# A change to a kernel

A Trainium2 kernel in Tile for eight cores. Each change is traced through the code before it is run; then its result is given, and at the end why.

## The inputs

From the reference program:

~~~python
kernel_name = 'mk_xattn_ffn_d1_seqx_r8_068f8f'
~~~

The reference program's inputs, by name, type and shape, before any split over the cores:

~~~text
x: bfloat16 [8, 128, 512]
ctx_4096: bfloat16 [8, 128, 512]
L0_xattn_Wq: bfloat16 [512, 4096]
L0_xattn_Wk: bfloat16 [512, 512]
L0_xattn_Wv: bfloat16 [512, 512]
L0_xattn_Wo: bfloat16 [4096, 512]
L0_ffn_w_gate: bfloat16 [1376, 512]
L0_ffn_w_up: bfloat16 [1376, 512]
L0_ffn_w_down: bfloat16 [512, 1376]
~~~

## The kernel

This version passes the check below.

~~~python
from concourse import mybir
from concourse.libnrt import PhysicalAddress
from concourse.masks import make_identity
from concourse.replica_groups import get_dma_mask_from_physical, logical_to_physical_core_id
F32 = mybir.dt.float32
BF16 = mybir.dt.bfloat16
U16 = mybir.dt.uint16
I32 = mybir.dt.int32
I16 = mybir.dt.int16
ALU = mybir.AluOpType
ACTF = mybir.ActivationFunctionType
AX = mybir.AxisListType
H = 512
I_ALL = 1376
IS = I_ALL // 8
NCH = 11
ISP = IS + 4
IW = NCH * 128
WGU = 4 * 2 * ISP
WDC = NCH * 64
QMAX = 65535.0
MAGIC = 12582912.0
EPS = 1e-5
ATT_SCALE = 1.0 / (128.0 ** 0.5)
def input_shard_spec():
    ax = ("core_a", "core_b", "hbm")
    return {
        "x": (ax, None, None),
        "ctx_4096": (ax, None, None),
        "L0_ffn_w_gate": (ax, None),
        "L0_ffn_w_up": (ax, None),
        "L0_ffn_w_down": (ax, None),
    }
def kernel(tc, ins, outs):
    nc = tc.nc
    groups = [list(range(8))]
    out = outs[0]
    with (
        tc.sbuf_pool(name="const", bufs=1) as cst,
        tc.sbuf_pool(name="big", bufs=1) as big,
    ):
        wsend = big.tile([128, WGU], BF16, name="wsend")
        wdsend = big.tile([128, WDC], BF16, name="wdsend")
        wall = big.tile([128, 8, WGU], BF16, name="wall")
        wdall = big.tile([128, 8, WDC], BF16, name="wdall")
        rx = [big.tile([n, 9, 1], F32, name=f"rx{i}") for i, n in enumerate((2, 2, 6))]
        osend = [big.tile([128, H // 2], BF16, name=f"osend{i}") for i in range(2)]
        oall = [big.tile([128, 7, H // 2], BF16, name=f"oall{i}") for i in range(2)]
        xt = big.tile([128, H], BF16, name="xt")
        ct = big.tile([128, H], BF16, name="ct")
        wk = big.tile([128, 4, 512], BF16, name="wk")
        wv = big.tile([128, 4, 512], BF16, name="wv")
        wq = [big.tile([128, 4, 1024], BF16, name=f"wq{g}") for g in range(4)]
        wo = [big.tile([128, 8, 512], BF16, name=f"wo{g}") for g in range(4)]
        wgu_n = big.tile([128, 3, 512], BF16, name="wgu_n")
        wd_n = big.tile([128, 704], BF16, name="wd_n")
        wz = big.tile([128, 256], BF16, name="wz")
        nc.vector.memset(wz[:], 0.0)
        nc.vector.memset(wgu_n[:, 2, :], 0.0)
        kview = ins["L0_xattn_Wk"][:, :].rearrange("(c p) n -> p c n", p=128)
        vview = ins["L0_xattn_Wv"][:, :].rearrange("(c p) n -> p c n", p=128)
        qview = ins["L0_xattn_Wq"][:, :].rearrange("(c p) n -> p c n", p=128)
        oview = ins["L0_xattn_Wo"][:, :].rearrange("(h p) n -> p h n", p=128)
        wg_d, wu_d, wd_d = ins["L0_ffn_w_gate"], ins["L0_ffn_w_up"], ins["L0_ffn_w_down"]
        nc.sync.dma_start(out=xt[:], in_=ins["x"][0])
        nc.scalar.dma_start(out=ct[:], in_=ins["ctx_4096"][0])
        nc.sync.dma_start(out=wk[:, :, 0:256], in_=kview[:, :, 0:256])
        nc.scalar.dma_start(out=wk[:, :, 256:512], in_=kview[:, :, 256:512])
        nc.sync.dma_start(out=wq[0][:, :, 0:512], in_=qview[:, :, 0:512])
        nc.sync.dma_start(out=wv[:], in_=vview)
        nc.sync.dma_start(out=wgu_n[:, 0, :], in_=wg_d[0:128, :])
        nc.sync.dma_start(out=wq[0][:, :, 512:1024], in_=qview[:, :, 512:1024])
        nc.sync.dma_start(out=wgu_n[:, 1, :], in_=wu_d[0:128, :])
        for g in range(3):
            for lo in (0, 512):
                nc.sync.dma_start(out=wq[g + 1][:, :, lo:lo + 512],
                                  in_=qview[:, :, (g + 1) * 1024 + lo:(g + 1) * 1024 + lo + 512])
            if g == 0:
                nc.sync.dma_start(out=wgu_n[0:44, 2, :], in_=wg_d[128:IS, :])
                nc.sync.dma_start(out=wgu_n[64:108, 2, :], in_=wu_d[128:IS, :])
            if g == 1:
                nc.sync.dma_start(out=wd_n[0:64, :], in_=wd_d[:, 0:704])
                nc.sync.dma_start(out=wd_n[64:128, :], in_=wd_d[:, I_ALL - 704:I_ALL])
            nc.sync.dma_start(out=wo[g][:], in_=oview[:, g * 8:g * 8 + 8, :])
        nc.sync.dma_start(out=wo[3][:], in_=oview[:, 24:32, :])
        identb = cst.tile([128, 128], BF16, name="identb")
        identf = cst.tile([128, 128], F32, name="identf")
        mask2 = cst.tile([2, 3], F32, name="mask2")
        mask6 = cst.tile([6, 6], F32, name="mask6")
        nhalf = cst.tile([128, 1], F32, name="nhalf")
        make_identity(nc, identb[:])
        make_identity(nc, identf[:])
        nc.gpsimd.memset(nhalf[:], -0.5)
        for r in rx:
            nc.vector.memset(r[:, 8, :], 0.0)
        def ln_stats(src, tag):
            st6 = cst.tile([128, 6], F32, name=f"st6{tag}")
            mv = cst.tile([128, 2], F32, name=f"mv{tag}")
            rstd = cst.tile([128, 1], F32, name=f"rstd{tag}")
            nc.vector.bn_stats(st6[:], src)
            nc.vector.bn_aggr(mv[:], st6[:])
            ve = cst.tile([128, 1], F32, name=f"ve{tag}")
            nc.vector.tensor_scalar(ve[:], mv[:, 1:2], EPS, None, ALU.add)
            nc.gpsimd.tensor_tensor(rstd[:], ve[:], nhalf[:], ALU.pow)
            return mv, rstd
        with tc.manual_schedule(), tc.collective(
            replica_groups=groups,
            sems=11,
            shared_outs=[wall[:], wdall[:], *(r[:, 0:8, :] for r in rx), *(o[:] for o in oall)],
        ) as cc:
            sem_w, sem_d, *sem_x = cc.sems
            sem_o = sem_x[3:9]
            with (
                tc.sbuf_pool(name="att", bufs=2) as att,
                tc.psum_pool(name="pacc", bufs=1) as pacc,
                tc.psum_pool(name="ptr", bufs=2) as ptr,
                tc.psum_pool(name="pmm", bufs=2) as pmm,
                tc.psum_pool(name="psc", bufs=2) as psc,
            ):
                hsT = big.tile([128, 4, 256], BF16, name="hsT")
                def warm_a(n):
                    wp = psc.tile([128, 2, 256], F32, name="ss")
                    for _ in range(n):
                        nc.tensor.matmul(wp[:, 0, :], lhsT=wz[:, 0:128], rhs=wz[:], start=True, stop=True)
                kT = big.tile([128, 4, 256], BF16, name="kT")
                vt = big.tile([128, 2, 512], BF16, name="vt")
                kps = [pmm.tile([128, 512], F32, name="mm") for _ in range(2)]
                def k_proj(t, heads):
                    for kvh in heads:
                        for c in range(4):
                            nc.tensor.matmul(
                                kps[t][:, kvh * 128:(kvh + 1) * 128],
                                lhsT=wk[:, c, kvh * 128:(kvh + 1) * 128],
                                rhs=hsT[:, c, t * 128:(t + 1) * 128], start=c == 0, stop=c == 3)
                warm_a(11)
                tps = ptr.tile([128, 8, 128], BF16, name="tps")
                for c in range(4):
                    nc.tensor.transpose(tps[:, c, :], ct[:, c * 128:(c + 1) * 128], identb[:])
                mv, rstd = ln_stats(xt[:], "a")
                nc.scalar.copy(hsT[:, :, 0:128], tps[:, 0:4, :])
                warm_a(3)
                xn = big.tile([128, H], BF16, name="xn")
                nc.vector.tensor_scalar(xn[:], xt[:], mv[:, 0:1], rstd[:], ALU.subtract, ALU.mult)
                k_proj(0, (0,))
                tps = ptr.tile([128, 8, 128], BF16, name="tps")
                for c in range(4):
                    nc.tensor.transpose(tps[:, c, :], xn[:, c * 128:(c + 1) * 128], identb[:])
                k_proj(0, (1, 2, 3))
                nc.vector.tensor_copy(hsT[:, :, 128:256], tps[:, 0:4, :])
                nc.scalar.copy(kT[:, :, 0:128], kps[0][:].rearrange("p (a b) -> p a b", a=4))
                k_proj(1, range(4))
                nc.scalar.copy(kT[:, :, 128:256], kps[1][:].rearrange("p (a b) -> p a b", a=4))
                nc.vector.memset(mask2[:, 0:1], 1.0 / QMAX)
                nc.vector.tensor_copy(mask2[:, 1:2], identf[0:2, 1:2])
                nc.vector.tensor_copy(mask2[:, 2:3], identf[0:2, 0:1])
                idp = identf[0:6, 0:6].rearrange("p (a b) -> p b a", b=2)
                nc.vector.tensor_copy(mask6[:, 3:6], idp[:, 1, :])
                nc.vector.tensor_tensor(mask6[:, 0:3], idp[:, 0, :], idp[:, 1, :], ALU.add)
                nc.vector.tensor_scalar(mask6[:, 0:3], mask6[:, 0:3], 1.0 / QMAX, None, ALU.mult)
                def v_proj(t, cr=range(4)):
                    if cr[0] == 0:
                        vps[t] = pmm.tile([128, 512], F32, name="mm")
                    for c in cr:
                        nc.tensor.matmul(vps[t][:], lhsT=hsT[:, c, t * 128:(t + 1) * 128],
                                         rhs=wv[:, c, :], start=c == 0, stop=c == 3)
                    if cr[-1] == 3:
                        nc.scalar.copy(vt[:, t, :], vps[t][:])
                vps = {}
                acc = [pacc.tile([128, 512], F32, name=f"acc{hf}")[:, 0:256] for hf in range(2)]
                for hf in range(2):
                    nc.tensor.matmul(acc[hf], lhsT=identb[:], rhs=xt[:, hf * 256:hf * 256 + 256],
                                     start=True, stop=False)
                def q_proj(i, defer=False):
                    qT = att.tile([128, 4, 128], BF16, name="qT", bufs=3)
                    g, b = divmod(i, 2)
                    ps = pmm.tile([128, 512], F32, name="mm")
                    p2 = ptr.tile([128, 8, 128], BF16, name="tps")[:].rearrange("p a b -> p (a b)").bitcast(F32) if i == 1 else ps[:]
                    for j in range(4):
                        hh = b * 4 + j
                        dst = p2 if j > 1 else ps[:]
                        for c in range(4):
                            nc.tensor.matmul(
                                dst[:, j * 128:(j + 1) * 128],
                                lhsT=wq[g][:, c, hh * 128:(hh + 1) * 128],
                                rhs=hsT[:, c, 128:256], start=c == 0, stop=c == 3)
                        if i == 1 and j % 2:
                            nc.vector.tensor_scalar(qT[:, j - 1:j + 1, :].rearrange("p a b -> p (a b)"),
                                                    dst[:, j * 128 - 128:j * 128 + 128], ATT_SCALE, None, ALU.mult)
                            if j == 1:
                                quant_am(1, 0, 4)
                    def evac():
                        if i in (2, 7):
                            nc.vector.tensor_scalar(qT[:].rearrange("p a b -> p (a b)"), ps[:], ATT_SCALE, None, ALU.mult)
                        elif i != 1:
                            nc.scalar.activation(qT[:].rearrange("p a b -> p (a b)"), ps[:], ACTF.Copy, scale=ATT_SCALE)
                    if defer:
                        return qT, evac
                    evac()
                    return qT
                def scores(i, qT, mid=None, half=None, ahalf=None):
                    g = i // 2
                    P = att.tile([128, 4, 256], BF16, name="P", bufs=3)
                    nm = att.tile([128, 4], F32, name="nm", bufs=3)
                    rs = att.tile([128, 4], F32, name="rs", bufs=3)
                    ri = att.tile([128, 4], F32, name="ri", bufs=3)
                    Pn = att.tile([128, 4, 256], BF16, name="Pn", bufs=3)
                    sss = []
                    for b in range(2):
                        ss = psc.tile([128, 2, 256], F32, name="ss")
                        sss.append(ss)
                        for j in range(2):
                            nc.tensor.matmul(ss[:, j, :], lhsT=qT[:, b * 2 + j, :], rhs=kT[:, g, :],
                                             start=True, stop=True)
                        nc.vector.tensor_reduce(nm[:, b * 2:b * 2 + 2], ss[:], AX.X, ALU.max, negate=True)
                        if half and b == 0:
                            half()
                    if mid:
                        mid()
                    for b in range(2):
                        if ahalf and b:
                            ahalf()
                        for j in range(2):
                            h = b * 2 + j
                            nc.scalar.activation(P[:, h, :], sss[b][:, j, :], ACTF.Exp,
                                                 bias=nm[:, h:h + 1], accum_out=rs[:, h:h + 1])
                    def fin(dve=(), act=(), parts=range(2), hook=None):
                        for b in parts:
                            nc.vector.reciprocal(ri[:, b * 2:b * 2 + 2], rs[:, b * 2:b * 2 + 2])
                            if hook and b:
                                hook()
                            for j in range(2):
                                h = b * 2 + j
                                if h in act:
                                    nc.scalar.activation(Pn[:, h, :], P[:, h, :], ACTF.Copy, scale=ri[:, h:h + 1])
                                    continue
                                eng = nc.vector if h in dve else nc.gpsimd
                                eng.tensor_scalar(Pn[:, h, :], P[:, h, :], ri[:, h:h + 1], 1.0,
                                                  ALU.mult, ALU.mult)
                        return Pn
                    return fin
                def flat(ap):
                    return ap.rearrange("p a b -> p (a b)")
                def p_tr(Pn, last=False, flip=0):
                    pT = att.tile([128, 2, 512], BF16, name="pT")
                    tps = ptr.tile([128, 8, 128], BF16, name="tps")
                    tp2 = ptr.tile([128, 8, 128], BF16, name="tps") if last else tps
                    for t in range(2):
                        dst = tp2 if t else tps
                        for j in range(4):
                            nc.tensor.transpose(dst[:, t * 4 + j, :], Pn[:, j, t * 128:(t + 1) * 128], identb[:])
                        if last:
                            (nc.scalar.copy if t ^ flip else nc.vector.tensor_copy)(
                                pT[:, t, :], flat(dst[:, t * 4:t * 4 + 4, :]))
                    if not last:
                        nc.vector.tensor_copy(flat(pT[:]), flat(tps[:]))
                    return pT
                def pv(i, pT, split=False, cp=nc.vector.tensor_copy):
                    g = i // 2
                    oT = att.tile([128, 4, 128], BF16, name="oT")
                    ps = pmm.tile([128, 512], F32, name="mm")
                    if not split:
                        for t in range(2):
                            nc.tensor.matmul(ps[:], lhsT=vt[:, t, g * 128:(g + 1) * 128], rhs=pT[:, t, :],
                                             start=t == 0, stop=t == 1)
                        cp(flat(oT[:]), ps[:])
                        return oT
                    ss = psc.tile([128, 2, 256], F32, name="ss")
                    for hf, dst in enumerate((ps[:, 0:256], ss[:, 0, :])):
                        for t in range(2):
                            nc.tensor.matmul(dst, lhsT=vt[:, t, g * 128:(g + 1) * 128],
                                             rhs=pT[:, t, hf * 256:hf * 256 + 256],
                                             start=t == 0, stop=t == 1)
                        (nc.scalar.copy if hf else nc.vector.tensor_copy)(flat(oT[:, 2 * hf:2 * hf + 2, :]), dst)
                    return oT
                def wo_mm(i, oT, heads=range(4)):
                    g, b = divmod(i, 2)
                    order = [(j, hf) for j in heads for hf in range(2)]
                    if i == 7:
                        order = [(j, hf) for hf in range(2) for j in heads]
                    for j, hf in order:
                        nc.tensor.matmul(acc[hf], lhsT=oT[:, j, :],
                                         rhs=wo[g][:, b * 4 + j, hf * 256:hf * 256 + 256],
                                         start=False, stop=i == 7 and j == 3)
                qw = {}
                def quant_1(k, lo, w):
                    src = (wgu_n[:].rearrange("p a b -> p (a b)") if k < 3 else wd_n[:])[:, lo:lo + w]
                    nb = w // 32
                    am = att.tile([128, nb], F32, name=f"am{k}", bufs=1)
                    sc = att.tile([128, nb], F32, name=f"sc{k}", bufs=1)
                    iv = att.tile([128, nb], F32, name=f"iv{k}", bufs=1)
                    qi = att.tile([128, w], I16, name=f"qi{k}", bufs=1)
                    wf = att.tile([128, w if k < 3 else 848], BF16, name=f"wf{k}", bufs=1)
                    if k == 3:
                        nc.gpsimd.memset(wf[:, 704:848], 0.0)
                        qw["d"] = wf
                        wf = wf[:, 0:704]
                    s3 = src.rearrange("p (n b) -> p n b", b=32)
                    qw[k] = (s3, sc, iv, qi, wf, nb, am)
                def quant_am(k, lo, hi):
                    s3, am = qw[k][0], qw[k][6]
                    nc.vector.tensor_reduce(am[:, lo:hi], s3[:, lo:hi, :], AX.X, ALU.max, apply_absolute_value=True)
                def quant_1b(k):
                    s3, sc, iv, qi, wf, nb, am = qw[k]
                    nc.vector.tensor_scalar(sc[:], am[:], 1.0 / 7.0, 1e-12, ALU.mult, ALU.max)
                def quant_1c(k):
                    s3, sc, iv, qi, wf, nb, am = qw[k]
                    nc.vector.reciprocal(iv[:], sc[:])
                def quant_2(k, eng):
                    s3, sc, iv, qi, wf, nb, _ = qw[k]
                    eng.tensor_tensor(qi[:].rearrange("p (n b) -> p n b", b=32), s3,
                                      iv[:].unsqueeze(2).broadcast_to([128, nb, 32]), ALU.mult)
                def quant_3(k, eng=nc.vector):
                    s3, sc, iv, qi, wf, nb, _ = qw[k]
                    eng.tensor_scalar(qi[:], qi[:], -8.0, 7.0, ALU.max, ALU.min)
                    nc.gpsimd.tensor_tensor(wf[:].rearrange("p (n b) -> p n b", b=32),
                                            qi[:].rearrange("p (n b) -> p n b", b=32),
                                            sc[:].unsqueeze(2).broadcast_to([128, nb, 32]), ALU.mult)
                d4 = wsend[:].rearrange("p (j c u k) -> p c u k j", j=16, c=4, u=2)
                wdp = att.tile([128, 12, 64], BF16, name="wdp", bufs=1)
                def wd_perm(eng):
                    wv4 = wdp[:].rearrange("p k (r j) -> p r k j", j=16)
                    for k0, nk in ((0, 10), (10, 2)):
                        src = qw["d"][:, 16 * k0:16 * k0 + 4 * IS].rearrange("p (r f) -> p r f", f=IS)
                        eng(wv4[:, :, k0:k0 + nk, :],
                            src[:, :, 0:nk * 16].rearrange("p r (k j) -> p r k j", j=16))
                def quant_b(k):
                    wf = qw[k][4]
                    tps = ptr.tile([128, 8, 128], BF16, name="tps")
                    if k < 3:
                        for c in range(4):
                            nc.tensor.transpose(tps[:, c, :], wf[:, c * 128:(c + 1) * 128], identb[:])
                        if k < 2:
                            nc.scalar.copy(d4[:, :, k, 0:8, :],
                                           tps[:, 0:4, :].rearrange("p c (k j) -> p c k j", j=16))
                        else:
                            for u in range(2):
                                nc.scalar.copy(d4[:, :, u, 8:11, :], tps[:, 0:4, u * 64:u * 64 + 48].rearrange(
                                    "p c (k j) -> p c k j", j=16))
                        return
                    tps2 = ptr.tile([128, 8, 128], BF16, name="tps")
                    wdf = wdp[:].rearrange("p k f -> p (k f)")
                    for k in range(NCH):
                        nc.tensor.transpose((tps2 if k > 7 else tps)[:, k % 8, :], wdf[:, k * 64:k * 64 + 128],
                                            identb[:])
                    return tps, tps2
                def wd_evac(tt):
                    d3 = wdsend[:].rearrange("p (k f) -> p k f", k=NCH)
                    for tp, k0, nk in ((tt[0], 0, 8), (tt[1], 8, 3)):
                        for lo in (0, 64):
                            nc.scalar.copy(d3[lo:lo + 64, k0:k0 + nk, :], tp[lo:lo + 64, 0:nk, lo:lo + 64])
                qTs, fin, Pn, oT = {}, {}, {}, None
                qTs[0] = q_proj(0)
                v_proj(0)
                quant_1(0, 0, 512)
                quant_am(0, 0, 16)
                quant_1b(0)
                quant_1c(0)
                quant_2(0, nc.gpsimd)
                quant_3(0, nc.gpsimd)
                fin[0] = scores(0, qTs[0])
                v_proj(1, range(2))
                quant_1(1, 512, 512)
                qTs[1] = q_proj(1)
                quant_am(1, 4, 16)
                v_proj(1, range(2, 4))
                Pn[0] = fin[0](act=(1, 3), dve=(0, 2), hook=lambda: quant_1b(1))
                def q_half():
                    quant_1c(1)
                    quant_2(1, nc.gpsimd)
                def q2():
                    qTs[2] = q_proj(2)
                fin[1] = scores(1, qTs[1], q2, q_half)
                for i in range(4):
                    if i == 0:
                        fin[1](parts=(0,))
                    pT = p_tr(Pn[i])
                    if i == 2:
                        quant_b(1)
                        quant_1(3, 0, 704)
                        quant_am(3, 0, 22)
                        quant_1b(3)
                    if i == 1:
                        quant_1(2, 1024, 512)
                        quant_am(2, 0, 16)
                        quant_1b(2)
                        quant_1c(2)
                    if i == 0:
                        Pn[1] = fin[1](parts=(1,), act=(3,), dve=(2,))
                        qTs[3], q3_evac = q_proj(3, True)
                    else:
                        Pn[i + 1] = fin[i + 1](act=(3,))
                        if i == 1:
                            quant_2(2, nc.gpsimd)
                        if i == 2:
                            quant_3(2)
                            quant_1c(3)
                        if i == 3:
                            quant_3(3)
                    if i == 1:
                        quant_b(0)
                    if oT is not None:
                        wo_mm(i - 1, oT)
                    if i == 3:
                        quant_b(2)
                        inc_g = cc.remote_dma_broadcast_einops(wall[:], wsend[:], remote_sem=sem_w,
                                                               repeat="R p f -> S p R f")
                    if i == 0:
                        def mid0():
                            qTs["o"] = pv(0, pT, cp=nc.scalar.copy)
                            q3_evac()
                        fin[2] = scores(2, qTs[2], mid0)
                        oT = qTs["o"]
                        quant_3(1)
                    else:
                        if i == 1:
                            late = []
                            oT = pv(i, pT, cp=lambda *a: late.append(a))
                        if i == 1:
                            def mid1():
                                qTs[4], qTs["e"] = q_proj(4, True)
                            fin[3] = scores(3, qTs[3], mid1, None, lambda: qTs["e"]())
                        else:
                            def half2():
                                qTs["o"] = pv(i, pT)
                            def mid2():
                                qTs[i + 3], qTs["e"] = q_proj(i + 3, True)
                            fin[i + 2] = scores(i + 2, qTs[i + 2], mid2, half2, lambda: qTs["e"]())
                            oT = qTs["o"]
                        if i == 1:
                            nc.vector.tensor_copy(*late[0])
                    if i == 2:
                        quant_2(3, nc.gpsimd)
                pT = p_tr(Pn[4])
                Pn[5] = fin[5]()
                wo_mm(3, oT)
                fin[6] = scores(6, qTs[6])
                oT = pv(4, pT)
                qTs[7] = q_proj(7)
                pT = p_tr(Pn[5], True)
                Pn[6] = fin[6](act=(1, 3))
                wo_mm(4, oT, range(2))
                fin[7] = scores(7, qTs[7])
                oT5 = pv(5, pT)
                pT = p_tr(Pn[6])
                wo_mm(4, oT, range(2, 4))
                wo_mm(5, oT5, range(2))
                Pn[7] = fin[7](dve=(1, 3), act=(2,))
                wd_perm(nc.gpsimd.tensor_copy)
                oT = pv(6, pT, True)
                wo_mm(5, oT5, range(2, 4))
                pT = p_tr(Pn[7], True, 1)
                wo_mm(6, oT, range(2))
                oT7 = pv(7, pT, True)
                wo_mm(6, oT, range(2, 4))
                wo_mm(7, oT7)
                wd_ps = quant_b(3)
                cc.wait_inc(sem_w, inc_g, acquire=[wall[:]])
                x1 = big.tile([128, H], F32, name="x1")
                xh = big.tile([128, H], BF16, name="xh")
                xj = [big.tile([128, H], BF16, name=f"xj{k}") for k in range(2)]
                st62 = cst.tile([128, 2, 6], F32, name="st62")
                mv = cst.tile([128, 2], F32, name="mvb")
                rstd = cst.tile([128, 1], F32, name="rstdb")
                ve = cst.tile([128, 1], F32, name="veb")
                rm = cst.tile([128, 2], F32, name="rm")
                hsl = [slice(0, 256), slice(256, 512)]
                for hf in range(2):
                    nc.vector.bn_stats(st62[:, hf, :], acc[hf])
                    nc.scalar.copy(xh[:, hsl[hf]], acc[hf])
                nc.vector.bn_aggr(mv[:], st62[:])
                nc.vector.tensor_scalar(ve[:], mv[:, 1:2], EPS, None, ALU.add)
                nc.gpsimd.tensor_tensor(rstd[:], ve[:], nhalf[:], ALU.pow)
                for k, sign in enumerate((1.0, -1.0)):
                    nc.vector.tensor_scalar(xj[k][:], xh[:], sign, -3.0e38, ALU.mult, ALU.max,
                                            accum_out=rm[:, k:k + 1])
                for hf in range(2):
                    nc.scalar.copy(x1[:, hsl[hf]], acc[hf])
                wd_evac(wd_ps)
                st0 = cst.tile([128, 2], F32, name="st0")
                nc.vector.tensor_scalar(st0[:, 0:1], rm[:, 0:1], mv[:, 0:1], rstd[:], ALU.subtract, ALU.mult)
                nc.vector.tensor_scalar(st0[:, 1:2], rm[:, 1:2], mv[:, 0:1], rstd[:], ALU.add, ALU.mult)
                hn = big.tile([128, H], F32, name="hn")
                wm = pmm.tile([128, 512], F32, name="mm")
                for _ in range(5):
                    nc.tensor.matmul(wm[:], lhsT=identb[:], rhs=wv[:, 0, :], start=True, stop=True)
            with (
                tc.sbuf_pool(name="ffn", bufs=1) as ffn,
                tc.psum_pool(name="pgu", bufs=1, reuse_waits="tile") as pgu,
            ):
                ub = [pgu.tile([128, 512], F32, name=f"ub{r}") for r in range(4)]
                gb = [pgu.tile([128, 512], F32, name=f"gb{r}") for r in range(4)]
                wscr = [3]
                def warm(n, w=512):
                    for _ in range(n):
                        nc.tensor.matmul(ub[wscr[0]][:, 0:w], lhsT=identb[:], rhs=wv[:, 0, 0:w], start=True, stop=True)
                def small(n, tag):
                    return ffn.tile([128, n], F32, name=tag)
                class Exch:
                    def __init__(self, k, n):
                        self.k, self.n = k, n
                        i = (2, 0, 2)[k]
                        self.w = 3 if n == 2 else 6
                        self.pt = gb[i][0:n, 384:512]
                        self.pb = gb[i + 1][:, 384 + 8 * k:384 + 8 * k + self.w]
                    def transpose(self, st):
                        nc.tensor.transpose(self.pt, st, identf[:])
                    def send(self):
                        k, n = self.k, self.n
                        loc = ffn.tile([n, 1], F32, name=f"loc{k}")
                        nc.vector.tensor_reduce(loc[:], self.pt, AX.X, ALU.max)
                        inc = cc.remote_dma_broadcast_einops(rx[k][:, 0:8, :], loc[:], remote_sem=sem_x[k],
                                                             repeat="R p f -> S p R f")
                        cc.wait_inc(sem_x[k], inc, acquire=[rx[k][:, 0:8, :]])
                    def gather(self):
                        k, n = self.k, self.n
                        gm = ffn.tile([n, 1], F32, name=f"gm{k}")
                        nc.vector.tensor_reduce(gm[:], rx[k][:].rearrange("p a b -> p (a b)"), AX.X, ALU.max)
                        nc.tensor.matmul(self.pb, lhsT=gm[:].broadcast_to([n, 128]),
                                         rhs=mask2[:] if n == 2 else mask6[:], start=True, stop=True)
                    def params(self, floor, sign=None, neg=False):
                        k = self.k
                        rec, inv, zp = small(1, f"rec{k}"), small(1, f"inv{k}"), small(1, f"zp{k}")
                        zq = ffn.tile([128, 1], U16, name=f"zq{k}")
                        nc.vector.reciprocal(rec[:], self.pb[:, 0:1])
                        nc.vector.scalar_tensor_tensor(zq[:], rec[:], floor, self.pb[:, 1:2], ALU.min, ALU.mult)
                        if sign is None:
                            nc.vector.tensor_scalar(inv[:], rec[:], floor, None, ALU.min)
                        else:
                            nc.vector.tensor_scalar(inv[:], rec[:], floor, sign, ALU.min, ALU.mult)
                        nc.vector.tensor_copy(zp[:], zq[:])
                        if neg:
                            nzp = small(1, f"nzp{k}")
                            nc.vector.tensor_scalar(nzp[:], zq[:], -1.0, None, ALU.mult)
                            return inv, zp, nzp
                        return inv, zp
                dmy = ffn.tile([128, 1], F32, name="dmy")
                nc.scalar.activation(dmy[:], st0[:, 0:1], ACTF.Silu)
                e0 = Exch(0, 2)
                e0.transpose(st0[:])
                e0.send()
                inc_d = cc.remote_dma_broadcast_einops(wdall[:], wdsend[:], remote_sem=sem_d,
                                                       repeat="R p f -> S p R f")
                cc.wait_inc(sem_d, inc_d, acquire=[wdall[:]])
                for o in oall:
                    nc.gpsimd.memset(o[:], 0.0)
                nc.vector.tensor_scalar(hn[:], x1[:], mv[:, 0:1], rstd[:], ALU.subtract, ALU.mult)
                warm(4)
                def hn_tr(c):
                    nc.tensor.transpose(ub[c // 2][:, c % 2 * 128:c % 2 * 128 + 128],
                                        hn[:, c * 128:(c + 1) * 128], identf[:])
                hn_tr(0)
                e0.gather()
                for c in range(1, 4):
                    hn_tr(c)
                warm(3)
                inv0, zp0 = e0.params(1e12)
                hq = ffn.tile([128, 4, 128], U16, name="hq")
                hT = ffn.tile([128, 4, 128], BF16, name="hT")
                nc.vector.tensor_scalar(flat(hq[:, 0:2, :]), ub[0][:, 0:256], inv0[:], zp0[:], ALU.mult, ALU.add)
                nc.scalar.activation(flat(hq[:, 2:4, :]), ub[1][:, 0:256], ACTF.Identity, bias=zp0[:], scale=inv0[:])
                for c in (0, 2):
                    nc.vector.tensor_scalar(flat(hT[:, c:c + 2, :]), flat(hq[:, c:c + 2, :]), zp0[:], None, ALU.subtract)
                s0, hsh, rs0 = small(1, "s0"), small(1, "hsh"), small(1, "rs0")
                FM = small(3, "FM")
                nc.vector.tensor_scalar(s0[:], e0.pb[:, 0:1], 1e-12, None, ALU.max)
                nc.vector.tensor_scalar(hsh[:], s0[:], 0.5, None, ALU.mult)
                nc.vector.reciprocal(rs0[:], s0[:])
                nc.vector.memset(FM[:, 1:2], 1e-12)
                nc.vector.tensor_scalar(FM[:, 0:1], rs0[:], 1e-12, None, ALU.mult)
                nc.vector.tensor_scalar(FM[:, 2:3], rs0[:], 1e-12, None, ALU.mult)
                def wide(dt, tag):
                    return ffn.tile([128, IW], dt, name=tag)
                rg, r2 = small(8, "rg"), small(24, "r2")
                rgv = rg[:].rearrange("p (a b) -> p a b", a=2)
                r2v = r2[:].rearrange("p (a b) -> p a b", a=6)
                nc.gpsimd.memset(r2[:], 0.0)
                ob = wide(BF16, "ob")
                st1, st2 = small(2, "st1"), small(6, "st2")
                th, dg, uf, pp = (wide(F32, t) for t in ("th", "dg", "uf", "pp"))
                gs, ue, pr, po, ju, jv = (wide(BF16, t) for t in ("gs", "ue", "pr", "po", "ju", "jv"))
                qg, qu, sq, q2 = (wide(U16, t) for t in ("qg", "qu", "sq", "q2"))
                oi = wide(I32, "oi")
                bs = [slice(0, 384), slice(384, 768), slice(768, 1152), slice(1152, IW)]
                bw = [384, 384, 384, 256]
                c01 = slice(0, 768)
                cs = bs
                wallf = wall[:].rearrange("p r f -> p (r f)")
                wst = 8 * NCH
                def gu_lhs(k, up, c):
                    q = (2 * c + up) * NCH + k
                    return wallf[:, q:q + 127 * wst + 1:wst]
                def gu_mm(bank, j, up):
                    for k in range(3 * j, min(3 * j + 3, NCH)):
                        o = k % 3 * 128
                        for c in range(4):
                            nc.tensor.matmul(bank[:, o:o + 128], lhsT=gu_lhs(k, up, c), rhs=hT[:, c, :],
                                             start=c == 0, stop=c == 3)
                def fold(junk, src, sl, sign, dst):
                    nc.vector.tensor_scalar(junk[:, sl], src[:, sl], sign, 0.0, ALU.mult, ALU.max, accum_out=dst)
                def g_copy(j):
                    nc.scalar.copy(gs[:, cs[j]], gb[j][:, 0:bw[j]])
                def g_stats(j):
                    fold(ju, gs, cs[j], 1.0, rgv[:, 0, j:j + 1])
                    fold(jv, gs, cs[j], -1.0, rgv[:, 1, j:j + 1])
                def raw_p(j):
                    nc.scalar.activation(pr[:, cs[j]], gb[j][:, 0:bw[j]], ACTF.Silu, scale=s0[:])
                def u_copy(j):
                    nc.scalar.copy(ue[:, cs[j]], ub[j][:, 0:bw[j]])
                def raw_o(j):
                    nc.gpsimd.tensor_tensor(po[:, cs[j]], pr[:, cs[j]], ue[:, cs[j]], ALU.mult)
                for j in range(4):
                    gu_mm(gb[j], j, 0)
                gu_mm(ub[0], 0, 1)
                gu_mm(ub[1], 1, 1)
                def p_fold(j):
                    fold(ju, pr, cs[j], -1.0, r2v[:, 3, j:j + 1])
                def u_fold(j, neg, sl=None):
                    fold(jv if neg else ju, ue, sl or cs[j], -1.0 if neg else 1.0, r2v[:, neg, j:j + 1])
                def o_fold(j, neg, sl):
                    fold(jv if neg else ju, po, sl, -1.0 if neg else 1.0, r2v[:, 4 + neg, j:j + 1])
                g_copy(0)
                raw_p(0)
                for j in (1, 2, 3):
                    g_copy(j)
                raw_p(1)
                raw_p(2)
                u_copy(0)
                u_copy(1)
                raw_p(3)
                g_stats(0)
                p_fold(0)
                for j in (1, 2, 3):
                    g_stats(j)
                nc.vector.tensor_reduce(st1[:], rgv, AX.X, ALU.max)
                p_fold(1)
                e1 = Exch(1, 2)
                e1.transpose(st1[:])
                gu_mm(ub[2], 2, 1)
                gu_mm(ub[3], 3, 1)
                u_copy(2)
                nc.scalar.activation(r2v[:, 2, 0:1], st1[:, 0:1], ACTF.Silu, scale=s0[:])
                u_copy(3)
                nc.scalar.activation(dg[:, 0:1], s0[:], ACTF.Tanh)
                raw_o(0)
                e1.send()
                p_fold(2)
                sg, ig, zp1, nzp1, hs, hbias = (small(1, t) for t in ("sg", "ig", "zp1", "nzp1", "hs", "hbias"))
                zq1 = ffn.tile([128, 1], U16, name="zq1")
                raw_o(1)
                raw_o(2)
                u_fold(0, 0, c01)
                u_fold(0, 1, c01)
                p_fold(3)
                e1.gather()
                warm(7)
                u_fold(2, 0)
                u_fold(2, 1)
                nc.vector.tensor_tensor(sg[:], e1.pb[:, 0:1], FM[:, 0:1], ALU.max)
                nc.gpsimd.tensor_tensor(hs[:], sg[:], hsh[:], ALU.mult)
                raw_o(3)
                u_fold(3, 0)
                nc.vector.reciprocal(ig[:], sg[:])
                u_fold(3, 1)
                nc.vector.tensor_tensor(zq1[:], e1.pb[:, 1:2], ig[:], ALU.mult)
                o_fold(0, 0, cs[0])
                nc.vector.tensor_copy(zp1[:], zq1[:])
                nc.gpsimd.tensor_scalar(nzp1[:], zp1[:], -1.0, None, ALU.mult)
                nc.gpsimd.tensor_tensor(hbias[:], nzp1[:], hs[:], ALU.mult)
                def q_gate(j, eng):
                    if eng is nc.scalar:
                        eng.activation(qg[:, bs[j]], gs[:, bs[j]], ACTF.Identity, bias=zp1[:], scale=ig[:])
                    else:
                        eng.tensor_scalar(qg[:, bs[j]], gs[:, bs[j]], ig[:], zp1[:], ALU.mult, ALU.add)
                def sig(j):
                    nc.scalar.activation(th[:, bs[j]], qg[:, bs[j]], ACTF.Tanh, bias=hbias[:], scale=hs[:])
                def sig_q(j, eng):
                    eng.tensor_scalar(sq[:, bs[j]], th[:, bs[j]], 32768.0, 32768.0, ALU.mult, ALU.add)
                def silu(j):
                    nc.vector.scalar_tensor_tensor(pp[:, bs[j]], qg[:, bs[j]], zp1[:], sq[:, bs[j]],
                                                   ALU.subtract, ALU.mult)
                def dgt(j):
                    nc.scalar.activation(dg[:, bs[j]], qg[:, bs[j]], ACTF.Identity, bias=nzp1[:])
                def pp_pool(j):
                    nc.gpsimd.tensor_tensor(pp[:, bs[j]], dg[:, bs[j]], sq[:, bs[j]], ALU.mult)
                for j in (1, 2):
                    q_gate(j, nc.gpsimd)
                q_gate(0, nc.scalar)
                for j in range(3):
                    sig(j)
                dgt(2)
                sig_q(0, nc.gpsimd)
                o_fold(0, 1, cs[0])
                for neg in range(2):
                    o_fold(1, neg, slice(384, IW))
                nc.vector.tensor_reduce(st2[:], r2v, AX.X, ALU.max)
                q_gate(3, nc.vector)
                sig(3)
                dgt(3)
                e2 = Exch(2, 6)
                e2.transpose(st2[:])
                e2.send()
                sig_q(1, nc.vector)
                silu(0)
                sig_q(2, nc.gpsimd)
                pp_pool(2)
                sig_q(3, nc.gpsimd)
                e2.gather()
                silu(1)
                SI, INV, ZP, NZP = (small(3, t) for t in ("SI", "INV", "ZP", "NZP"))
                ZQ = ffn.tile([128, 3], U16, name="ZQ")
                invp, inv3, hi3 = small(1, "invp"), small(1, "inv3"), small(1, "hi3")
                nc.vector.tensor_tensor(SI[:], e2.pb[:, 0:3], FM[:], ALU.max)
                nc.vector.reciprocal(INV[:], SI[:])
                nc.vector.tensor_tensor(ZQ[:], e2.pb[:, 3:6], INV[:], ALU.mult)
                nc.vector.scalar_tensor_tensor(invp[:], INV[:, 1:2], 2.0 / 65536.0, hs[:], ALU.mult, ALU.mult)
                nc.vector.tensor_copy(ZP[:], ZQ[:])
                pp_pool(3)
                nc.vector.tensor_scalar(NZP[:], ZQ[:], -1.0, None, ALU.mult)
                nc.vector.scalar_tensor_tensor(inv3[:], INV[:, 2:3], SI[:, 1:2], SI[:, 0:1], ALU.mult, ALU.mult)
                invu, zpu, nzpu, zpp, nzp3 = INV[:, 0:1], ZP[:, 0:1], NZP[:, 0:1], ZP[:, 1:2], NZP[:, 2:3]
                for sl in (bs[0], slice(384, 1152), bs[3]):
                    nc.scalar.activation(q2[:, sl], pp[:, sl], ACTF.Identity, bias=zpp, scale=invp[:])
                nc.scalar.activation(dg[:, bs[3]], q2[:, bs[3]], ACTF.Identity, bias=NZP[:, 1:2])
                nc.vector.tensor_scalar(qu[:, bs[0]], ue[:, bs[0]], invu, zpu, ALU.mult, ALU.add)
                nc.vector.tensor_scalar(qu[:, 384:], ue[:, 384:], invu, zpu, ALU.mult, ALU.add)
                nc.vector.tensor_scalar(uf[:, bs[0]], qu[:, bs[0]], nzpu, inv3[:], ALU.add, ALU.mult)
                nc.vector.tensor_scalar(hi3[:], NZP[:, 2:3], QMAX, None, ALU.add)
                for j in (1, 2, 3):
                    nc.gpsimd.tensor_scalar(uf[:, bs[j]], qu[:, bs[j]], nzpu, inv3[:], ALU.add, ALU.mult)
                nc.gpsimd.tensor_tensor(th[:, bs[3]], dg[:, bs[3]], uf[:, bs[3]], ALU.mult)
                nc.gpsimd.tensor_scalar(sq[:, bs[3]], th[:, bs[3]], ZP[:, 2:3], 1.0, ALU.add, ALU.mult)
                nc.tensor.matmul(ub[wscr[0]][0:1, 0:1], lhsT=ZP[:, 0:1], rhs=NZP[:, 0:1], start=True, stop=True)
                warm(7)
                dn = [ub[0][:, 0:256], ub[1][:, 0:256]]
                def down(hf, c):
                    nc.tensor.matmul(dn[hf].rearrange("p (a b) -> p a b", a=4), lhsT=ob[:, c * 128:(c + 1) * 128],
                                     rhs=wdall[:, 4 * hf:4 * hf + 4, c * 64:(c + 1) * 64],
                                     start=c == 0, stop=c == NCH - 1)
                def downs(hf, j):
                    for c in range(*chunks[j]):
                        down(hf, c)
                chunks = [(0, 3), (3, 6), (6, 9), (9, 11)]
                def o_mul(j):
                    nc.vector.scalar_tensor_tensor(oi[:, bs[j]], q2[:, bs[j]], zpp, uf[:, bs[j]],
                                                   ALU.subtract, ALU.mult)
                def o_clip(j, eng):
                    eng.tensor_scalar(ob[:, bs[j]], oi[:, bs[j]], hi3[:], nzp3, ALU.min, ALU.max)
                q3 = ffn.tile([128, 384], U16, name="q3")
                o_mul(0)
                o_mul(1)
                nc.scalar.activation(q3[:], oi[:, bs[1]], ACTF.Identity, bias=ZP[:, 2:3])
                o_clip(0, nc.vector)
                o_mul(2)
                nc.scalar.activation(ob[:, bs[1]], q3[:], ACTF.Identity, bias=nzp3)
                o_clip(2, nc.vector)
                nc.vector.tensor_scalar(ob[:, bs[3]], sq[:, bs[3]], nzp3, None, ALU.add)
                s3 = small(1, "s3")
                for j in range(4):
                    downs(0, j)
                for j in range(4):
                    downs(1, j)
                nc.vector.tensor_scalar(s3[:], SI[:, 2:3], s0[:], None, ALU.mult)
                for hf in range(2):
                    sl = slice(hf * 256, hf * 256 + 256)
                    nc.vector.scalar_tensor_tensor(osend[hf][:], dn[hf], s3[:], x1[:, sl], ALU.mult, ALU.add)
                pieces = [(0, range(1, 3)), (0, range(4, 7)), (0, range(3, 8, 4)),
                          (1, range(1, 3)), (1, range(3, 7)), (1, range(7, 8))]
                ov = out[:, :, :].rearrange("r p f -> p r f")
                for arm in tc.SwitchCoreId([mybir.EngineType.Pool, mybir.EngineType.SP, mybir.EngineType.Activation], n=128):
                    rank = arm.logical % 8
                    cores = [logical_to_physical_core_id(arm.logical - rank + r, arm.node_id_4) for r in range(8)]
                    root = PhysicalAddress.from_phys(cores[0], node_id=arm.node_id_4)
                    masks = [get_dma_mask_from_physical(c, cores[0]) for c in cores]
                    if rank:
                        for k, (hf, rs) in enumerate(pieces):
                            if rank not in rs:
                                continue
                            if rank % 4 == 3:
                                nc.gpsimd.tensor_copy(osend[hf][:, 0:16], osend[hf][:, 0:16])
                            cc.remote_dma(oall[hf][:, rank - 1, :], osend[hf][:], remote_sem=sem_o[k],
                                          pid=root.pnc, routing_id=root.rid, dma_engine_mask=masks[rank])
                    else:
                        nc.scalar.dma_start(out=out[0][:, 0:256], in_=osend[0][:])
                        nc.gpsimd.dma_start(out=out[0][:, 256:512], in_=osend[1][:])
                        for k, (hf, rs) in enumerate(pieces):
                            src = oall[hf][:, rs[0] - 1:rs[-1]:rs.step, :]
                            cc.wait_inc(sem_o[k], sum(masks[r].bit_count() for r in rs), acquire=[src])
                            eng = nc.scalar if k % 2 else nc.sync
                            eng.dma_start(out=ov[:, rs[0]:rs[-1] + 1:rs.step, hf * 256:hf * 256 + 256], in_=src)
~~~

## The check

Each version is built for the chip and then run in the instruction-level simulator with its race detector on. The run must end, and the outputs must be finite and agree with the reference within bounds. A version can fail by a data race, a semaphore race, a deadlock, NaN or inf, wrong values, a read of memory that it has not written, or a refusal by the build. The simulator fills memory that was never written with NaN and refuses most reads of bytes that still belong to an earlier tile. Tile gives a tile its slot at its first write; tiles of one tag take their slots in the order in which the code first writes them, while other ready work may be reordered; a deadlock over slots is found when the kernel is built. The race detector takes semaphore waits and drains, with what follows from them, as order. Queue order serves between TensorE's matmuls and transposes, except in the row-tile case below; on another engine it does not order a compute instruction's write after an earlier compute instruction's read, whatever the distance. It also counts as data races, when nothing orders them, two engines on one PSUM bank and 32-partition quadrant, reads included; two matmuls from different row tiles of one tiling mode into one bank and quadrant; and two Pool instructions in which different Q7 cores both read or both write the same 16 partitions, the cores being counted from each operand's start partition. A wait on an engine's compute instruction covers its earlier compute instructions. Most reads of SBUF or PSUM bytes last written under another tensor's name are refused, padding included.

## Change 1, to the kernel above

~~~diff
--- before.py
+++ after.py
@@ -589,8 +589,8 @@
                 def gu_lhs(k, up, c):
                     q = (2 * c + up) * NCH + k
                     return wallf[:, q:q + 127 * wst + 1:wst]
-                def gu_mm(bank, j, up):
-                    for k in range(3 * j, min(3 * j + 3, NCH)):
+                def gu_mm(bank, j, up, ks=None):
+                    for k in ks or range(3 * j, min(3 * j + 3, NCH)):
                         o = k % 3 * 128
                         for c in range(4):
                             nc.tensor.matmul(bank[:, o:o + 128], lhsT=gu_lhs(k, up, c), rhs=hT[:, c, :],
@@ -611,7 +611,7 @@
                 for j in range(4):
                     gu_mm(gb[j], j, 0)
                 gu_mm(ub[0], 0, 1)
-                gu_mm(ub[1], 1, 1)
+                gu_mm(ub[1], 1, 1, range(3, 5))
                 def p_fold(j):
                     fold(ju, pr, cs[j], -1.0, r2v[:, 3, j:j + 1])
                 def u_fold(j, neg, sl=None):
@@ -625,8 +625,6 @@
                 raw_p(1)
                 raw_p(2)
                 u_copy(0)
-                u_copy(1)
-                raw_p(3)
                 g_stats(0)
                 p_fold(0)
                 for j in (1, 2, 3):
@@ -635,6 +633,9 @@
                 p_fold(1)
                 e1 = Exch(1, 2)
                 e1.transpose(st1[:])
+                gu_mm(ub[1], 1, 1, range(5, 6))
+                u_copy(1)
+                raw_p(3)
                 gu_mm(ub[2], 2, 1)
                 gu_mm(ub[3], 3, 1)
                 u_copy(2)
@@ -648,13 +649,14 @@
                 zq1 = ffn.tile([128, 1], U16, name="zq1")
                 raw_o(1)
                 raw_o(2)
-                u_fold(0, 0, c01)
-                u_fold(0, 1, c01)
-                p_fold(3)
+                u_fold(0, 0)
+                u_fold(0, 1)
+                u_fold(1, 0)
+                u_fold(1, 1)
                 e1.gather()
                 warm(7)
+                p_fold(3)
                 u_fold(2, 0)
-                u_fold(2, 1)
                 nc.vector.tensor_tensor(sg[:], e1.pb[:, 0:1], FM[:, 0:1], ALU.max)
                 nc.gpsimd.tensor_tensor(hs[:], sg[:], hsh[:], ALU.mult)
                 raw_o(3)
@@ -662,8 +664,9 @@
                 nc.vector.reciprocal(ig[:], sg[:])
                 u_fold(3, 1)
                 nc.vector.tensor_tensor(zq1[:], e1.pb[:, 1:2], ig[:], ALU.mult)
+                u_fold(2, 1)
+                nc.vector.tensor_copy(zp1[:], zq1[:])
                 o_fold(0, 0, cs[0])
-                nc.vector.tensor_copy(zp1[:], zq1[:])
                 nc.gpsimd.tensor_scalar(nzp1[:], zp1[:], -1.0, None, ALU.mult)
                 nc.gpsimd.tensor_tensor(hbias[:], nzp1[:], hs[:], ALU.mult)
                 def q_gate(j, eng):
~~~

### Trace

1. The diff, hunk by hunk.
 - `gu_mm` gains `ks=None` and loops over `ks or range(...)`.
 - The early up-projection into bank `ub[1]` covers k=3,4 only.
 - `u_copy(1)` and `raw_p(3)` leave their place after `u_copy(0)`.
 - After `e1.transpose` come the matmuls for k=5 into `ub[1]`, then `u_copy(1)` and `raw_p(3)`.
 - `u_fold(0, *, c01)` becomes four folds into `r2v` columns 0 and 1. `p_fold(3)` moves behind `e1.gather()` and `warm(7)`.
 - `u_fold(2, 1)` moves behind `zq1`, and the `zp1` copy moves ahead of `o_fold(0, 0, ...)`.
 - No tile, tag, pool or semaphore is added.

2. Coverage of k. `range(3, 5)` and `range(5, 6)` are non-empty, so `ks or` takes them. The first call has k=3 (o=0) and k=4 (o=128); the second has k=5 (o=256). The old loop for j=1 was range(3, 6), giving o=0,128,256. Other calls leave `ks` None, and j=3 still gives 9,10. For k=5, up=1, q=(2c+1)*11+5: 16, 38, 60, 82. With wst=88, the stop is q+127*88+1, at most 82+11176+1=11259, and `wallf` has 8*WGU = 8*4*2*176 = 11264 columns. The access stays inside.

3. Does the later k=5 group damage columns 0..255 of `ub[1]`? Its c=0 matmul has `start=True`, which clears written bits over the whole bank. The Trainium skill's PSUM page states that only bits are cleared and bytes not written keep their data. Groups k=3 and k=4 have had their c=3 matmul, and nothing accumulates into them later. Columns 0..255 keep their finished sums. The next users of the bank, `down(0/1, ...)`, open with `start=c == 0`.

4. Does the transpose between the two parts disturb anything? `Exch(1, 2)` has i=0: `pt` is `gb[0][0:2, 384:512]` and `pb` is `gb[1][:, 392:395]`. Neither is `ub[1]`. The fp32 transpose clears bits in `gb[0]`, whose gate groups closed earlier; its columns 0..383 were read by `g_copy(0)` and `raw_p(0)`, both traced before it. Tile orders a PE write after other engines' reads of the same bank, so the collision between PE and ScalarE is held off there.

5. Who else touches `ub[1]` around k=5? Before, `hn_tr(2)`, `hn_tr(3)` wrote it and the `hq` activation read it; the first matmuls already depend on that through `hT`. After, `u_copy(1)` reads columns 0..383 on ScalarE, now traced behind k=5, so its wait is on that last PE write and covers k=3,4. `warm(7)` writes `ub[3]`, since `wscr = [3]`. Nothing reads `ub[1]` between the two parts, as the old `u_copy(1)` is gone from there.

6. Could the new order form a wait cycle? Schedule is manual, so the orders are as written.
 - PE: gate banks, `ub[0]`, k=3,4, transpose (waits for `st1`), k=5, `ub[2]`, `ub[3]`, gather matmul.
 - ScalarE: `g_copy(0)`, `raw_p(0)`, `g_copy(1..3)`, `raw_p(1)`, `raw_p(2)`, `u_copy(0)`, `u_copy(1)` (waits for k=5), `raw_p(3)`, `u_copy(2)`, Silu on `st1`, `u_copy(3)`, Tanh.
 - VectorE up to `st1`: `g_stats(0)`, `p_fold(0)`, `g_stats(1..3)`. These need `g_copy(0..3)` and `raw_p(0)`, all ahead of `u_copy(1)`.
 So `st1` needs nothing behind k=5, the transpose goes, and k=5 releases `u_copy(1)`. `p_fold(1)` needs `raw_p(1)`, also earlier. No cycle on this stretch.

7. VectorE after that: `loc` reduce of `pt`, `p_fold(2)` (needs `raw_p(2)`), `u_fold(0,*)`, `u_fold(1,*)` (need `u_copy(1)`), the `gm` reduce, then `p_fold(3)` (needs `raw_p(3)`), `u_fold(2,0)`, `sg`, `u_fold(3,0)`, `ig`, `u_fold(3,1)`, `zq1`, `u_fold(2,1)`, `zp1`, `o_fold(0,0)`. Pool: `raw_o(0..2)`, `hs` (needs `sg`), `raw_o(3)`, `nzp1` (needs `zp1`), `hbias`. `o_fold(0,0)` needs only `raw_o(0)`, ahead of all of that. ScalarE's own list waits on none of these. The exchange with peers still goes out before the receive is consumed, so no core waits for a peer's later step.

8. Are moved reads after their writers? `raw_o(1)` reads `pr` written by `raw_p(1)` and `ue` written by `u_copy(1)`, both traced earlier. `raw_o(3)` reads `pr[:, cs[3]]` and `ue[:, cs[3]]`, from `raw_p(3)` and `u_copy(3)`, both earlier. `zp1` reads `zq1` after its write. `u_fold(2, 1)` reads `ue[:, 768:1152]`, written by `u_copy(2)`. `raw_p(3)` reads `gb[3]` before `e2.gather` writes `gb[3][:, 400:406]`, in trace order, so Tile adds the wait.

9. Values of the maxima. `r2` is 24 wide, viewed 6 by 4. Formerly row 0 column 0 held the maximum over 0..767 and column 1 stayed 0 from the memset. Now columns 0 and 1 hold maxima over 0..383 and 384..767, each already clamped at 0 by the fold's initial 0.0. `tensor_reduce(st2, r2v, ...)` takes the maximum over all four columns: the same number. Every other cell is still written: rows 3 by `p_fold(0..3)`, row 2 column 0 by Silu, rows 4,5 by `o_fold`.

10. Could the wider set of accumulator writes race with the Pool memset of `r2`? The memset `nc.gpsimd.memset(r2[:], 0.0)` is traced earlier on the same tile, as for the columns formerly written, so Tile adds a cross-engine wait. Junk outputs `ju`, `jv` are written on VectorE alone and never read; overlaps are writes by one engine, tracked like the rest.

11. ScalarE tables: `raw_p(3)` and the `st1` Silu both still precede the Tanh, so only order inside one group of calls changes. Operands keep legal engines: PSUM is read by ScalarE and VectorE only, and Pool touches `pr`, `ue`, `po`, `hs`, all SBUF.

12. Weighing. No certain or possible fault was found. The riskiest new access is the k=5 group reopening bank `ub[1]` after columns 0..255 were finished; it closes because `start=c == 0` clears bits, not data, and `u_copy(1)` stands behind it. The second risk, a cycle through the transpose, closes because `st1` depends only on `g_copy` and `raw_p(0)`. The forecast is that the version passes.

Verdict before the run: it passes the check (chance of passing: 93 in 100).

### Result

The version passed the check.

## Why change 1 passed

A near version read memory that it had not written, or went out of bounds:

~~~text
concourse.bass_interp.WorkerFailure: Worker process crashed during simulation: 1 (exit code 1), 2 (exit code 1), 3 (exit code 1), 4 (exit code 1), 5 (exit code 1), 6 (exit code 1), 7 (exit code 1), 8 (exit code 1)
Worker 1 raised RuntimeError: Attempt to read data for psum tensor ub1_958 (id: 63) accessed memory that's partially uninitialized
(The other workers' errors are in this exception's `raised`, and on stderr.)
~~~

From that version to this one:

~~~diff
--- before.py
+++ after.py
@@ -626,6 +626,4 @@
                 raw_p(2)
                 u_copy(0)
-                u_copy(1)
-                raw_p(3)
                 g_stats(0)
                 p_fold(0)
@@ -637,4 +635,6 @@
                 e1.transpose(st1[:])
                 gu_mm(ub[1], 1, 1, range(5, 6))
+                u_copy(1)
+                raw_p(3)
                 gu_mm(ub[2], 2, 1)
                 gu_mm(ub[3], 3, 1)
@@ -650,11 +650,12 @@
                 raw_o(1)
                 raw_o(2)
-                u_fold(0, 0, c01)
-                u_fold(0, 1, c01)
-                p_fold(3)
+                u_fold(0, 0)
+                u_fold(0, 1)
+                u_fold(1, 0)
+                u_fold(1, 1)
                 e1.gather()
                 warm(7)
+                p_fold(3)
                 u_fold(2, 0)
-                u_fold(2, 1)
                 nc.vector.tensor_tensor(sg[:], e1.pb[:, 0:1], FM[:, 0:1], ALU.max)
                 nc.gpsimd.tensor_tensor(hs[:], sg[:], hsh[:], ALU.mult)
@@ -664,6 +665,7 @@
                 u_fold(3, 1)
                 nc.vector.tensor_tensor(zq1[:], e1.pb[:, 1:2], ig[:], ALU.mult)
+                u_fold(2, 1)
+                nc.vector.tensor_copy(zp1[:], zq1[:])
                 o_fold(0, 0, cs[0])
-                nc.vector.tensor_copy(zp1[:], zq1[:])
                 nc.gpsimd.tensor_scalar(nzp1[:], zp1[:], -1.0, None, ALU.mult)
                 nc.gpsimd.tensor_tensor(hbias[:], nzp1[:], hs[:], ALU.mult)
~~~

`u_copy(1)` reads `gb`'s partner bank over `bw[1]`, 384 columns of `ub[1]`. The change computes only k=3 and k=4 early (`range(3, 5)`), which fill columns 0 to 255. Columns 256 to 383 belong to k=5, now issued after `e1.transpose(st1[:])` as `gu_mm(ub[1], 1, 1, range(5, 6))`. The earlier `hn_tr(2)` and `hn_tr(3)` wrote only columns 0 to 255 of that tile, and `warm` writes `ub[3]`, so nothing else initialises the last third.

What keeps it right is that `u_copy(1)` stands directly behind the k=5 call. Tile orders a read only behind writes traced before it, so the copy waits for all three groups.

The near version left `u_copy(1)` after `u_copy(0)`, ahead of k=5. Its message, a read of "psum tensor ub1_958" that is "partially uninitialized", names this bank. It does not name the reading instruction, but that copy is the only read of `ub[1]` past column 255: the `hq` activation and `osend` read columns 0 to 255. The rule against unwritten reads comes from the check and the message.

Reopening the bank is also safe: the Trainium skill says a first matmul clears the bank's written bits, not its data, so the finished columns 0 to 255 survive, and no later matmul accumulates into those groups.

The trace in hindsight. The forecast was right. Step 5 decided it, with step 2's column count: the copy of columns 0 to 383 is traced behind k=5.

Step 9 has a false claim: "Every other cell is still written". Row 2 is written by Silu in column 0 only, and rows 4 and 5 by `o_fold` in columns 0 and 1 only; the other seven cells hold the zeros of `nc.gpsimd.memset(r2[:], 0.0)`, which leaves the maxima unchanged.

Step 3 says "The next users of the bank, `down(0/1, ...)`"; `dn[1]` alone is `ub[1]`, so only `down(1, ...)` uses it.

The run settles the doubts of steps 3, 6 and 10 for the simulator: values, no deadlock, no reported race. Chip behaviour is not run.

To carry over. When a group of matmuls that fills one PSUM tile is split and part is issued later, check that every copy of the whole range is traced behind the last part, and whether any earlier write covered the missing columns.
